# Fewer mask matmuls in the self-attention scores, and filler matmuls that keep TensorE's clock up in the projections and at the start of attention

A Trainium2 kernel in raw Bass, reviewed for correctness before it was run.

## The reference

~~~python
import numpy as np
import jax
import jax.numpy as jnp
def _softmax(x, axis=-1):
    return jax.nn.softmax(x, axis=axis)
def _gelu(x):
    return jax.nn.gelu(x, approximate=True)
def _silu(x):
    return jax.nn.silu(x)
def _sigmoid(x):
    return jax.nn.sigmoid(x)
def _layernorm(x, axis=-1, eps=1e-05):
    m = jnp.mean(x, axis=axis, keepdims=True)
    v = jnp.var(x, axis=axis, keepdims=True)
    return (x - m) / jnp.sqrt(v + eps)
def _scatter_add(tgt, idx, src, axis=0):
    return tgt.at[idx].add(src)
def _segment_sum(src, seg, n):
    return jax.ops.segment_sum(src, seg, n)
kernel_name = 'mk_decoder_preln_d1_seqx_r4_a88e6a'
def setup_inputs(seed: int=0):
    np.random.seed(seed)
    _w = jnp.asarray
    def _rec_inputs():
        import jax
        import jax.numpy as jnp
        _rk = jax.random.key(seed)
        x = -0.0002928 + 1 * jax.random.normal(jax.random.fold_in(_rk, 1), (4, 512, 256), jnp.float32)
        _lenS = 512 - jax.random.randint(jax.random.fold_in(_rk, 7), (4,), 0, max(1, 512 // 4) + 1, jnp.int32)
        _lenS2 = 1024 - jax.random.randint(jax.random.fold_in(_rk, 8), (4,), 0, max(1, 1024 // 4) + 1, jnp.int32)
        _ctx_768P = jax.random.normal(jax.random.fold_in(_rk, 11), (4, 16, 192), jnp.float32)
        _ctx_768c = jax.random.dirichlet(jax.random.fold_in(_rk, 511), 0.3 * jnp.ones((16,), jnp.float32), (4, 1024))
        _ctx_768t = jnp.einsum('bsk,bkd->bsd', _ctx_768c, _ctx_768P)
        _ctx_768t = _ctx_768t * jax.lax.rsqrt(jnp.mean(jnp.square(_ctx_768t)) + 1e-12) * 0.953939
        ctx_768 = 2.09791e-05 + 1.00001 * (_ctx_768t + 0.3 * jax.random.normal(jax.random.fold_in(_rk, 611), (4, 1024, 192), jnp.float32))
        return (x, ctx_768)
    x, ctx_768 = _rec_inputs()
    def _L0_attn_setup():
        import jax, jax.numpy as jnp
        import numpy as np
        EMBED_DIM = 256
        NUM_HEADS = 16
        HEAD_DIM = EMBED_DIM // NUM_HEADS
        B, N = (2, 512)
        BIAS_S = 32
        def _interp_matrix(n, s):
            pos = jnp.arange(n, dtype=jnp.float32) * ((s - 1) / (n - 1))
            i0 = jnp.floor(pos).astype(jnp.int32)
            i1 = jnp.minimum(i0 + 1, s - 1)
            frac = pos - i0.astype(jnp.float32)
            rows = jnp.arange(n)
            M = jnp.zeros((n, s), dtype=jnp.float32)
            M = M.at[rows, i0].add(1.0 - frac).at[rows, i1].add(frac)
            return M
        key = jax.random.key(seed)
        ks = jax.random.split(key, 12)
        std = 0.02
        d = {'x': jax.random.normal(ks[0], (B, N, EMBED_DIM), dtype=jnp.float32), 'Wq': jax.random.normal(ks[1], (EMBED_DIM, EMBED_DIM), dtype=jnp.float32) * std, 'bq': jnp.zeros((EMBED_DIM,), dtype=jnp.float32), 'Wk': jax.random.normal(ks[2], (EMBED_DIM, EMBED_DIM), dtype=jnp.float32) * std, 'bk': jnp.zeros((EMBED_DIM,), dtype=jnp.float32), 'Wv': jax.random.normal(ks[3], (EMBED_DIM, EMBED_DIM), dtype=jnp.float32) * std, 'bv': jnp.zeros((EMBED_DIM,), dtype=jnp.float32), 'Wo': jax.random.normal(ks[4], (EMBED_DIM, EMBED_DIM), dtype=jnp.float32) * std, 'bo': jnp.zeros((EMBED_DIM,), dtype=jnp.float32), 'gamma': jnp.ones((EMBED_DIM,), dtype=jnp.float32), 'beta': jnp.zeros((EMBED_DIM,), dtype=jnp.float32), 'rel_bias': jax.random.normal(ks[5], (NUM_HEADS, BIAS_S, BIAS_S), dtype=jnp.float32) * std}
        return d
    _L0_attn_all = _L0_attn_setup()
    _L0_attn_in = {k: v for k, v in _L0_attn_all.items() if k in ('Wq', 'bq', 'Wk', 'bk', 'Wv', 'bv', 'Wo', 'bo', 'gamma', 'beta', 'rel_bias')}
    del _L0_attn_all
    def _L0_xattn_setup():
        import jax, jax.numpy as jnp
        import numpy as np
        HEADS = 8
        DIM_HEAD = 128
        ATTN_MATRIX_SCALE = 1.5
        SCALE = DIM_HEAD ** (-0.5)
        def _split_heads(t):
            b, n, _ = t.shape
            t = t.reshape(b, n, HEADS, DIM_HEAD)
            return t.transpose(2, 0, 1, 3).reshape(HEADS, b * n, DIM_HEAD)
        key = jax.random.key(seed)
        ks = jax.random.split(key, 7)
        b, n, m = (2, 512, 512)
        qd, cd, inner = (256, 192, HEADS * DIM_HEAD)
        x = jax.random.normal(ks[0], (b, n, qd), dtype=jnp.float32)
        context = jax.random.normal(ks[1], (b, m, cd), dtype=jnp.float32)
        Wq = jax.random.normal(ks[2], (qd, inner), dtype=jnp.float32) * qd ** (-0.5)
        Wk = jax.random.normal(ks[3], (cd, inner), dtype=jnp.float32) * cd ** (-0.5)
        Wv = jax.random.normal(ks[4], (cd, inner), dtype=jnp.float32) * cd ** (-0.5)
        Wout = jax.random.normal(ks[5], (inner, qd), dtype=jnp.float32) * inner ** (-0.5)
        bout = jnp.zeros((qd,), dtype=jnp.float32)
        return {'x': x, 'context': context, 'Wq': Wq, 'Wk': Wk, 'Wv': Wv, 'Wout': Wout, 'bout': bout}
    _L0_xattn_all = _L0_xattn_setup()
    _L0_xattn_in = {k: v for k, v in _L0_xattn_all.items() if k in ('Wq', 'Wk', 'Wv', 'Wout', 'bout')}
    del _L0_xattn_all
    def _L0_ffn_setup():
        import jax, jax.numpy as jnp
        import numpy as np
        DIM = 256
        def _reference_tuple_inner(x, W_r, W_k, W_v, mu_r, mu_k):
            B, T, C = x.shape
            x_prev = jnp.concatenate([jnp.zeros((B, 1, C), x.dtype), x[:, :-1, :]], axis=1)
            xr = mu_r * x + (1.0 - mu_r) * x_prev
            xk = mu_k * x + (1.0 - mu_k) * x_prev
            r = jax.nn.sigmoid(jnp.einsum('btc,dc->btd', xr, W_r))
            k = jnp.einsum('btc,dc->btd', xk, W_k)
            k_act = jnp.square(jax.nn.relu(k))
            out = r * jnp.einsum('btc,dc->btd', k_act, W_v)
            new_state = x[:, -1, :]
            return (out, new_state)
        key = jax.random.key(seed)
        ks = jax.random.split(key, 6)
        B, T, C = (8, 512, DIM)
        x = jax.random.normal(ks[0], (B, T, C), dtype=jnp.float32)
        s = 1.0 / np.sqrt(C)
        W_r = jax.random.uniform(ks[1], (C, C), jnp.float32, -s, s)
        W_k = jax.random.uniform(ks[2], (C, C), jnp.float32, -s, s)
        W_v = jax.random.uniform(ks[3], (C, C), jnp.float32, -s, s)
        mu_r = jax.random.uniform(ks[4], (C,), jnp.float32)
        mu_k = jax.random.uniform(ks[5], (C,), jnp.float32)
        return {'x': x, 'W_r': W_r, 'W_k': W_k, 'W_v': W_v, 'mu_r': mu_r, 'mu_k': mu_k}
    _L0_ffn_all = _L0_ffn_setup()
    _L0_ffn_in = {k: v for k, v in _L0_ffn_all.items() if k in ('W_r', 'W_k', 'W_v', 'mu_r', 'mu_k')}
    del _L0_ffn_all
    return {'x': x, 'ctx_768': ctx_768, 'L0_attn_Wq': _L0_attn_in['Wq'], 'L0_attn_bq': _L0_attn_in['bq'], 'L0_attn_Wk': _L0_attn_in['Wk'], 'L0_attn_bk': _L0_attn_in['bk'], 'L0_attn_Wv': _L0_attn_in['Wv'], 'L0_attn_bv': _L0_attn_in['bv'], 'L0_attn_Wo': _L0_attn_in['Wo'], 'L0_attn_bo': _L0_attn_in['bo'], 'L0_attn_gamma': _L0_attn_in['gamma'], 'L0_attn_beta': _L0_attn_in['beta'], 'L0_attn_rel_bias': _L0_attn_in['rel_bias'], 'L0_xattn_Wq': _L0_xattn_in['Wq'], 'L0_xattn_Wk': _L0_xattn_in['Wk'], 'L0_xattn_Wv': _L0_xattn_in['Wv'], 'L0_xattn_Wout': _L0_xattn_in['Wout'], 'L0_xattn_bout': _L0_xattn_in['bout'], 'L0_ffn_W_r': _L0_ffn_in['W_r'], 'L0_ffn_W_k': _L0_ffn_in['W_k'], 'L0_ffn_W_v': _L0_ffn_in['W_v'], 'L0_ffn_mu_r': _L0_ffn_in['mu_r'], 'L0_ffn_mu_k': _L0_ffn_in['mu_k']}
def reference(x, ctx_768, L0_attn_Wq, L0_attn_bq, L0_attn_Wk, L0_attn_bk, L0_attn_Wv, L0_attn_bv, L0_attn_Wo, L0_attn_bo, L0_attn_gamma, L0_attn_beta, L0_attn_rel_bias, L0_xattn_Wq, L0_xattn_Wk, L0_xattn_Wv, L0_xattn_Wout, L0_xattn_bout, L0_ffn_W_r, L0_ffn_W_k, L0_ffn_W_v, L0_ffn_mu_r, L0_ffn_mu_k):
    import jax
    import jax.numpy as jnp
    def _L0_attn_ref(x, Wq, bq, Wk, bk, Wv, bv, Wo, bo, gamma, beta, rel_bias):
        import jax, jax.numpy as jnp
        import numpy as np
        EMBED_DIM = 256
        NUM_HEADS = 16
        HEAD_DIM = EMBED_DIM // NUM_HEADS
        B, N = (2, 512)
        BIAS_S = 32
        def _interp_matrix(n, s):
            pos = jnp.arange(n, dtype=jnp.float32) * ((s - 1) / (n - 1))
            i0 = jnp.floor(pos).astype(jnp.int32)
            i1 = jnp.minimum(i0 + 1, s - 1)
            frac = pos - i0.astype(jnp.float32)
            rows = jnp.arange(n)
            M = jnp.zeros((n, s), dtype=jnp.float32)
            M = M.at[rows, i0].add(1.0 - frac).at[rows, i1].add(frac)
            return M
        Bx, Nx, C = x.shape
        H, D = (NUM_HEADS, HEAD_DIM)
        scale = 1.0 / jnp.sqrt(jnp.float32(D))
        mu = jnp.mean(x, axis=-1, keepdims=True)
        var = jnp.mean(jnp.square(x - mu), axis=-1, keepdims=True)
        xn = (x - mu) * jax.lax.rsqrt(var + 1e-05) * gamma + beta
        q = (xn @ Wq.T + bq).reshape(Bx, Nx, H, D).transpose(0, 2, 1, 3)
        k = (xn @ Wk.T + bk).reshape(Bx, Nx, H, D).transpose(0, 2, 1, 3)
        v = (xn @ Wv.T + bv).reshape(Bx, Nx, H, D).transpose(0, 2, 1, 3)
        attn = jnp.einsum('bhnd,bhmd->bhnm', q, k) * scale
        M = _interp_matrix(Nx, BIAS_S)
        rel = jnp.einsum('ni,hij,mj->hnm', M, rel_bias, M)
        rel = rel.at[:, -1, :].set(0.0).at[:, :, -1].set(0.0)
        attn = attn + rel[None]
        mask = jnp.triu(jnp.ones((Nx, Nx), dtype=bool), k=1)
        attn = jnp.where(mask, -jnp.inf, attn)
        attn = jax.nn.softmax(attn, axis=-1)
        out = jnp.einsum('bhnm,bhmd->bhnd', attn, v)
        out = out.transpose(0, 2, 1, 3).reshape(Bx, Nx, C)
        out = out @ Wo.T + bo
        return out
    def _L0_xattn_ref(x, context, Wq, Wk, Wv, Wout, bout):
        import jax, jax.numpy as jnp
        import numpy as np
        HEADS = 8
        DIM_HEAD = 128
        ATTN_MATRIX_SCALE = 1.5
        SCALE = DIM_HEAD ** (-0.5)
        def _split_heads(t):
            b, n, _ = t.shape
            t = t.reshape(b, n, HEADS, DIM_HEAD)
            return t.transpose(2, 0, 1, 3).reshape(HEADS, b * n, DIM_HEAD)
        b, n, _ = x.shape
        qh = _split_heads(jnp.einsum('bnq,qi->bni', x, Wq))
        kh = _split_heads(jnp.einsum('bmc,ci->bmi', context, Wk))
        vh = _split_heads(jnp.einsum('bmc,ci->bmi', context, Wv))
        sim = jnp.einsum('hid,hjd->hij', qh, kh) * SCALE
        mean = jnp.mean(sim, axis=-1, keepdims=True)
        sim = (sim - mean) * ATTN_MATRIX_SCALE + mean
        attn = jax.nn.softmax(sim, axis=-1)
        out = jnp.einsum('hij,hjd->hid', attn, vh)
        out = out.reshape(HEADS, b, n, DIM_HEAD).transpose(1, 2, 0, 3)
        out = out.reshape(b, n, HEADS * DIM_HEAD)
        return jnp.einsum('bni,iq->bnq', out, Wout) + bout
    def _L0_ffn_ref(x, W_r, W_k, W_v, mu_r, mu_k):
        import jax, jax.numpy as jnp
        import numpy as np
        DIM = 256
        def _reference_tuple_inner(x, W_r, W_k, W_v, mu_r, mu_k):
            B, T, C = x.shape
            x_prev = jnp.concatenate([jnp.zeros((B, 1, C), x.dtype), x[:, :-1, :]], axis=1)
            xr = mu_r * x + (1.0 - mu_r) * x_prev
            xk = mu_k * x + (1.0 - mu_k) * x_prev
            r = jax.nn.sigmoid(jnp.einsum('btc,dc->btd', xr, W_r))
            k = jnp.einsum('btc,dc->btd', xk, W_k)
            k_act = jnp.square(jax.nn.relu(k))
            out = r * jnp.einsum('btc,dc->btd', k_act, W_v)
            new_state = x[:, -1, :]
            return (out, new_state)
        return _reference_tuple_inner(x, W_r, W_k, W_v, mu_r, mu_k)[0]
    x = x + _L0_attn_ref(_layernorm(x, axis=-1), L0_attn_Wq, L0_attn_bq, L0_attn_Wk, L0_attn_bk, L0_attn_Wv, L0_attn_bv, L0_attn_Wo, L0_attn_bo, L0_attn_gamma, L0_attn_beta, L0_attn_rel_bias)
    x = x + _L0_xattn_ref(_layernorm(x, axis=-1), ctx_768, L0_xattn_Wq, L0_xattn_Wk, L0_xattn_Wv, L0_xattn_Wout, L0_xattn_bout)
    x = x + _L0_ffn_ref(_layernorm(x, axis=-1), L0_ffn_W_r, L0_ffn_W_k, L0_ffn_W_v, L0_ffn_mu_r, L0_ffn_mu_k)
    return x
_drawn_inputs = setup_inputs
def setup_inputs(seed=0):
    import zlib
    import numpy as np
    out = dict(_drawn_inputs(seed))
    spreads = {'L0_attn_bq': (0.0, 0.8),
     'L0_attn_bk': (0.0, 2.0),
     'L0_attn_bv': (0.0, 0.301),
     'L0_attn_bo': (0.0, 0.1),
     'L0_attn_gamma': (1.0, 0.6),
     'L0_attn_beta': (0.0, 0.8),
     'L0_xattn_bout': (0.0, 0.1)}
    factors = {'L0_attn_Wq': 8.0,
     'L0_attn_Wk': 8.0,
     'L0_attn_Wv': 3.588,
     'L0_attn_rel_bias': 44.559,
     'L0_ffn_W_r': 3.356,
     'L0_ffn_mu_r': 7.049}
    for name, (base, spread) in spreads.items():
        noise = np.random.default_rng([zlib.crc32(name.encode()), seed]).standard_normal(out[name].shape)
        drawn = base * np.exp(spread * noise) if base else spread * noise
        out[name] = jnp.asarray(drawn.astype(out[name].dtype))
    for name, factor in factors.items():
        out[name] = (out[name] * factor).astype(out[name].dtype)
    return out
~~~

## The kernel before

This version passed the check below.

Parts that the change does not touch are left out, as marked.

~~~python
from contextlib import ExitStack
import numpy as np
import concourse.bass as bass
from concourse import mybir
ALU = mybir.AluOpType
ACT = mybir.ActivationFunctionType
AX = mybir.AxisListType
F32 = mybir.dt.float32
F32R = mybir.dt.float32r
P = 128
B, N, C = 4, 512, 256
T = B * N
NT = T // P
CH = C // P
EPS = 1e-5
SH, SD = 16, 16
BIAS_S = 32
QI = N // P
REL_ROWS = 2 * BIAS_S
STACK = REL_ROWS + 3 * SD
SLOT_ROWS = 2 * SD
PAIRS = SH // 2
PAIR_ROWS = 64
V_SPAN = QI * P + PAIR_ROWS
MASKED = -1e30
XH, XD = 8, 128
CD, M = 192, 1024
KEYS = B * M
TAIL = CD - P
LOGIT = 1.5 * XD ** -0.5
G = 8
GQ = T // G
BLK = 512
NB = KEYS // BLK
CHUNK = 1024
def flat(ap):
    return ap.rearrange("p a b -> p (a b)")
def decoder_layer(nc, a, out):
    with ExitStack() as ctx:
        x = ctx.enter_context(nc.sbuf_tensor("x", [P, NT, C], F32))
        ident = ctx.enter_context(nc.sbuf_tensor("ident", [P, P], F32))
        ctx_sum = ctx.enter_context(nc.sbuf_tensor("ctx_sum", [P, 2], F32))
        q_split = nc.dram_tensor("q_split", (C, 3, T), F32).ap()
        k_split = nc.dram_tensor("k_split", (C, 3, T), F32).ap()
        x2_split = nc.dram_tensor("x2_split", (G, P, 2, CH, GQ), F32).ap()
        ctx_split = nc.dram_tensor("ctx_split", (NB, P, 3, BLK), F32).ap()
        rel_split = nc.dram_tensor("rel_split", (SH, REL_ROWS, N), F32).ap()
        key_split = nc.dram_tensor("key_split", (REL_ROWS, N), F32).ap()
        k_shift = ctx.enter_context(nc.sbuf_tensor("k_shift", [P, XH], F32))
        x2_stored = [ctx.enter_context(nc.semaphore(f"x2_stored{g}")) for g in range(G)]
        with ExitStack() as keep:
            v_split = keep.enter_context(nc.sbuf_tensor("v_split", [P, NT, SH * SLOT_ROWS], F32R))
            streams = CrossStreams(nc, keep, a, ctx_split, v_split)
            with ExitStack() as until_finish:
                stacks = SelfStacks(nc, until_finish, v_split, q_split, k_split, rel_split, key_split)
                attn_late = until_finish.enter_context(nc.sbuf_tensor("attn_late", [P, B // 2, PAIRS, N], F32))
                self_projections(nc, a, x, ident, v_split, q_split, k_split, rel_split, key_split, stacks, attn_late)
                attn_early = until_finish.enter_context(nc.sbuf_tensor("attn_early", [P, B // 2, PAIRS, N], F32))
                attn_t = (attn_early, attn_late)
                wo_hi = until_finish.enter_context(nc.sbuf_tensor("wo_hi", [P, CH, C], F32R))
                wo_lo = until_finish.enter_context(nc.sbuf_tensor("wo_lo", [P, CH, C], F32R))
                self_attention(nc, a, x, ident, attn_t, wo_hi, wo_lo, stacks, ctx_split, ctx_sum)
                self_finish(nc, a, x, ident, attn_t, wo_hi, wo_lo, x2_split, x2_stored, ctx_sum, k_shift, streams)
            keys = [keep.enter_context(nc.sbuf_tensor(name, [P, KEYS], F32R)) for name in ("k_hi", "k_lo", "v_hi", "v_lo")]
            probs = keep.enter_context(nc.sbuf_tensor("xprobs", [P, 2, 2, KEYS], F32))
# ... lines 66 to 87 left out
class SelfStacks:
    SLOTS = 6
    STORES = B * CH * 2
    def __init__(self, nc, ctx, v_split, q_split, k_split, rel_split, key_split):
        def sb(name, shape, dt=F32):
            return ctx.enter_context(nc.sbuf_tensor(name, shape, dt))
        def sem(name):
            return ctx.enter_context(nc.semaphore(name))
# ... lines 96 to 111 left out
    def store_hi(self, sp, n):
        u = n % self.SLOTS
        sp.dma_start(self.stored_to(n)[0], self.stage_hi[:, u, :].bitcast(F32).rearrange(
            "p (a c) -> p a c", a=1).to_broadcast([P, 2, 512])).then_inc(self.stage_stored[u], 16)
    def store_lo(self, sp, n):
        u = n % self.SLOTS
        sp.dma_start(self.stored_to(n)[1], self.stage_lo[:, u, :].bitcast(F32)).then_inc(self.stage_stored[u], 16)
    def load_keys(self, sp):
        sp.dma_start(self.k_st[0:REL_ROWS].rearrange("r u k n -> r (u k) n").bitcast(F32),
                     self.key_split.rearrange("r (a n) -> r a n", a=1).to_broadcast([REL_ROWS, 6, N])).then_inc(self.keys_loaded, 16)
    def load_stacks(self, sp, n):
        p, b, u = n % PAIRS, n // PAIRS, n % 3
# ... lines 124 to 128 left out
        sp.dma_start(self.q_st[0:REL_ROWS, u].bitcast(F32),
                     self.rel_split[2 * p:2 * p + 2].rearrange("k r n -> r k n")).then_inc(self.stack_loaded[u], 16)
        for stack, split in zip((self.q_st, self.k_st), self.splits):
            sp.dma_start(stack[REL_ROWS:, u].bitcast(F32),
                         split[rows, :, cols].rearrange("(k d) j n -> (d j) k n", k=2)).then_inc(self.stack_loaded[u], 16)
    def load_v(self, sp, n):
        p, b, u = n % PAIRS, n // PAIRS, n % 2
# ... lines 136 to 139 left out
def self_projections(nc, a, x, ident, v_split, q_split, k_split, rel_split, key_split, stacks, attn_late):
    with ExitStack() as ctx:
        def sb(name, shape, dt=F32):
            return ctx.enter_context(nc.sbuf_tensor(name, shape, dt))
        def sem(name):
            return ctx.enter_context(nc.semaphore(name))
        TB = T // 512
        SLOTS = stacks.SLOTS
# ... lines 148 to 169 left out
        banks = ctx.enter_context(nc.psum_tensor("banks", [P, 8, 512], F32))
# ... lines 171 to 185 left out
        UNITS = [(tb, oh, w) for tb in range(TB) for oh in range(CH) for w in range(2)]
        EACH = len(UNITS) // TB
        FIRST, REST = slice(0, QI), slice(QI, NT)
        AUX = [("rel", p) for p in range(6)] + [("v", 0), ("v", 1), ("rel", 6), ("rel", 7)] + [("v", n) for n in range(2, NT // 2)]
        def aux_bank(kind, n):
            return banks[:, 5 + AUX.index((kind, n)) % 3, :]
        def v_parts(n):
            heads = v_split[:, 2 * n:2 * n + 2, :].rearrange("p t (h r) -> p (t h) r", r=SLOT_ROWS)
            return heads[:, :, 0:SD], heads[:, :, SD:]
        def by_head(bank):
            return bank.rearrange("p (h d) -> p h d", d=SD)
        @block.sync
        def _(sp):
# ... lines 199 to 205 left out
            with nc.allow_non_contiguous_dma(reason="a few per-channel vectors"):
# ... lines 207 to 209 left out
                sp.dma_start(bqk[:, 1, :], a["bk"].rearrange("(h p) -> p h", p=P)).then_inc(small_loaded, 16)
            sp.dma_start(bv_raw[:], a["bv"].rearrange("(a c) -> a c", a=1).to_broadcast([REL_ROWS, C])).then_inc(small_loaded, 16)
            sp.wait_ge(key_ready, 1)
            sp.dma_start(key_split, key_hi[:].bitcast(F32)).then_inc(key_stored, 16)
# ... lines 214 to 234 left out
        def _(pool):
            for q in range(4):
                pool.memset(lo_rows[BIAS_S * q:BIAS_S * (q + 1), :], -1.0 if q % 2 else 0.0).then_inc(lo_rows_ready, 1)
            pool.wait_ge(lo_rows_ready, 4)
            pool.memset(share[:].bitcast(F32), 1.0 / BIAS_S).then_inc(share_ready, 1)
            pool.wait_ge(share_ready, 1)
            pool.memset(flat(stacks.v_st[:]).bitcast(F32), 0.0).then_inc(zeroed, 1)
            pool.wait_ge(w_loaded, 48)
            pool.tensor_scalar(flat(w_raw[:, 0]), flat(w_raw[:, 0]), SD ** -0.5, None, ALU.mult).then_inc(w_scaled, 1)
            pool.wait_ge(zeroed, 1)
            for u in range(2):
                last = pool.memset(stacks.v_slots(u)[:, :, :, SLOT_ROWS:SLOT_ROWS + 1].bitcast(F32), 1.0)
            last.then_inc(v_padded, 1)
            for i, n in enumerate((1, 2, 0)):
                pool.wait_ge(w_hi_ready, i + 1)
                pool.tensor_tensor(flat(w_lo[:, n]), flat(w_raw[:, n]), flat(w_hi[:, n]).bitcast(F32),
                                   ALU.subtract).then_inc(w_lo_ready, 1)
# ... lines 252 to 258 left out
        def _(dve):
# ... lines 260 to 283 left out
            def rest_of_z(n):
                tb, h = n // CH, n % CH
                dve.wait_ge(z_hi_ready, n + 1)
                dve.tensor_tensor(z_lo[:, h, 512 * tb:512 * (tb + 1)], z_full[:, n % 2, :],
                                  z_hi[:, h, 512 * tb:512 * (tb + 1)].bitcast(F32), ALU.subtract).then_inc(z_lo_ready, 1)
# ... lines 289 to 350 left out
        def _(act):
# ... lines 352 to 361 left out
            def take_z(n):
# ... lines 363 to 368 left out
                act.activation(z_hi[:, h, 512 * tb:512 * (tb + 1)], banks[:, n % 2, :], ACT.Identity,
                               bias=beta[:, h:h + 1], scale=gamma[:, h:h + 1]).then_inc(z_hi_ready, 1)
            def round_pair(p):
                act.wait_ge(rel_done, p + 1)
# ... lines 373 to 375 left out
            def round_stage(n):
                tb, oh, w = UNITS[n]
                act.wait_ge(projected, n + 1)
                if n >= SLOTS:
                    act.wait_ge(stage_stored[n % SLOTS], 32 * (n // SLOTS))
                act.activation(stage_hi[:, n % SLOTS, :], banks[:, 2 + n % 3, :], ACT.Identity,
                               bias=bqk_scaled[:, w, oh:oh + 1]).then_inc(stage_hi_ready, 1)
            def round_v(n):
# ... lines 384 to 398 left out
            for n in (1, 2):
                act.copy(flat(w_hi[:, n]), flat(w_raw[:, n])).then_inc(w_hi_ready, 1)
            act.wait_ge(w_scaled, 1)
            act.copy(flat(w_hi[:, 0]), flat(w_raw[:, 0])).then_inc(w_hi_ready, 1)
            act.wait_ge(small_loaded, 16 * 5)
            for h in range(CH):
# ... lines 405 to 417 left out
            act.wait_ge(mask_loaded, 16)
            act.copy(stacks.mask[:], mask_raw[:])
            act.wait_ge(ident_loaded, 16)
            act.copy(stacks.ident_r[:], ident[:]).then_inc(stacks.const_ready, 1)
            for tb in range(TB):
                if tb >= 1:
# ... lines 424 to 435 left out
        def _(pe):
            def turn(tb):
                pe.wait_ge(y_ready, 4 * (tb + 1))
                for h in range(CH):
                    n = CH * tb + h
                    if n >= 2:
                        pe.wait_ge(z_hi_ready, n - 1)
                    for t in range(4):
                        last = pe.transpose(banks[:, n % 2, P * t:P * (t + 1)], y[:, (4 * tb + t) % 8, P * h:P * (h + 1)], ident[:])
                    last.then_inc(turned, 1)
            def take_aux(kind, n):
                at = AUX.index((kind, n)) - 3
                if at >= 0:
                    kind, n = AUX[at]
                    pe.wait_ge(rel_ready if kind == "rel" else v_lo_ready, n + 1)
            def interpolate(p):
                take_aux("rel", p)
                for i, rows in enumerate((rel_w_hi, rel_w_lo)):
                    last = pe.matmul(aux_bank("rel", p), rows[:, 2 * p:2 * p + 2].rearrange("i h r j -> i (h r j)"),
                                     key_hi[0:BIAS_S, :], start=i == 0, stop=i == 1)
                last.then_inc(rel_done, 1)
            def project(n):
                tb, oh, w = UNITS[n]
                if n % EACH == 0:
                    pe.wait_ge(z_lo_ready, CH * (tb + 1))
                if n >= 3:
                    pe.wait_ge(stage_lo_ready, n - 2)
                passes = [(ws, zs, h) for h in range(CH) for ws, zs in ((w_hi, z_hi), (w_hi, z_lo), (w_lo, z_hi))]
                for i, (ws, zs, h) in enumerate(passes):
                    last = pe.matmul(banks[:, 2 + n % 3, :], ws[:, w, h, P * oh:P * (oh + 1)],
                                     zs[:, h, 512 * tb:512 * (tb + 1)], start=i == 0, stop=i == len(passes) - 1)
                last.then_inc(projected, 1)
            def project_v(n):
                take_aux("v", n)
                bank = aux_bank("v", n)
                passes = [(ws, zs, h) for h in range(CH) for ws, zs in ((w_hi, z_hi), (w_lo, z_hi), (w_hi, z_lo))]
                for j in range(2):
                    t = 2 * n + j
                    pe.matmul(bank[:, C * j:C * (j + 1)], share[:], bv_rows[:], start=True, stop=False)
                    for i, (ws, zs, h) in enumerate(passes):
                        last = pe.matmul(bank[:, C * j:C * (j + 1)], zs[:, h, P * t:P * (t + 1)], ws[:, 2, h, :],
                                         start=False, stop=i == len(passes) - 1)
                last.then_inc(v_done, 1)
            pe.wait_ge(ident_loaded, 16)
            turn(0)
            pe.wait_ge(key_ready, 1)
            pe.wait_ge(rel_w_lo_ready, 1)
            for p in range(3):
                interpolate(p)
            pe.wait_ge(w_lo_ready, 3)
            for tb in range(TB):
                for n in range(EACH * tb, EACH * (tb + 1)):
                    project(n)
                for p in ((3, 4, 5), (6, 7), (), ())[tb]:
                    interpolate(p)
                if tb + 1 < TB:
                    turn(tb + 1)
                if tb == 0:
                    pe.wait_ge(share_ready, 1)
                    pe.wait_ge(bv_ready, 1)
                for n in range(2 * tb, 2 * tb + 2):
                    project_v(n)
TILE_AT = {3: 0, 0: 512, 2: 640, 1: 1024}
UNIT_TILES = [[(3, 0)], [(0, 0), (2, P)], [(1, 0)]]
TURN_BLOCKS = [[(i, 0) for i in range(4)], [(i, 1) for i in range(1, 4)] + [(3, 3)], [(2, 2), (3, 2)]]
HEAD_COLS = 1280
def self_attention(nc, a, x, ident, attn_t, wo_hi, wo_lo, stacks, ctx_split, ctx_sum):
    with ExitStack() as ctx:
        def sb(name, shape, dt=F32):
            return ctx.enter_context(nc.sbuf_tensor(name, shape, dt))
        def sem(name):
            return ctx.enter_context(nc.semaphore(name))
        def psum(name, shape):
            return ctx.enter_context(nc.psum_tensor(name, shape, F32))
        q_st, k_st, v_st, mask, ident_r = stacks.q_st, stacks.k_st, stacks.v_st, stacks.mask, stacks.ident_r
        stack_loaded, v_loaded = stacks.stack_loaded, stacks.v_loaded
        wo_raw, bo = sb("wo_raw", [P, CH, C]), sb("bo", [P, C])
        probs = sb("probs", [P, 2, 2, HEAD_COLS])
        pt_hi, pt_lo = sb("spt_hi", [P, 4, 512], F32R), sb("spt_lo", [P, 4, 512], F32R)
        ctx_in = sb("ctx_in", [P, 2, BLK])
        ctx_acc = sb("ctx_acc", [P, 2, BLK])
        ctx_out = sb("ctx_out", [P, 3, BLK], F32R)
        neg_max = sb("neg_max", [P, 2, QI, 2])
        s_ps = psum("s_ps", [P, 2, 2, 512])
        t_ps = psum("t_ps", [P, 3, 512])
        o_ps = psum("o_ps", [P, 512])
        scored, maxed, exped = sem("scored"), sem("maxed"), sem("exped")
        turned, pt_rounded, pt_ready = sem("turned"), sem("pt_rounded"), sem("pt_ready")
        weighed, attn_stored = sem("weighed"), sem("attn_stored")
        wo_loaded = sem("so_loaded")
        ctx_loaded, ctx_ready, ctx_stored, pool_self = sem("ctx_loaded"), sem("ctx_ready"), sem("ctx_stored"), sem("pool_self")
        block = ctx.enter_context(nc.Block())
        STEPS, STEPS_EACH = B * PAIRS, B // 2 * PAIRS
        LOADS = 16 * 3
        ROUND_OF = ((0, (0,)), (0, (1,)), (1, (0,)), (1, (1,)), (2, (0, 1)))
        ROUNDS = len(ROUND_OF)
        @block.sync
        def _(sp):
# ... lines 534 to 547 left out
            sp.dma_start(wo_raw[:], a["WoT"].rearrange("(h p) o -> p h o", p=P)).then_inc(wo_loaded, 16)
            sp.dma_start(bo[:], a["bo"].rearrange("(a c) -> a c", a=1).to_broadcast([P, C])).then_inc(wo_loaded, 16)
            for n in range(1, STEPS):
                if 3 <= n + 1 < STEPS:
# ... lines 552 to 557 left out
        def _(pool):
            chain = Chain(pool, pool_self)
            for b in range(NB):
                cols = slice(BLK * b, BLK * (b + 1))
                if b >= 1:
                    pool.wait_ge(ctx_ready, b)
# ... lines 564 to 575 left out
                if b == 0:
                    chain(pool.tensor_copy(ctx_acc[:], ctx_in[:]))
                else:
                    chain(pool.tensor_tensor(ctx_acc[:], ctx_acc[:], ctx_in[:], ALU.add))
                chain.wait()
                chain(pool.tensor_tensor(ctx_out[:, 1, :], ctx_in[:, 0, :], ctx_out[:, 0, :].bitcast(F32), ALU.subtract))
                chain.wait()
                pool.tensor_tensor(ctx_out[TAIL:, 2, :], ctx_in[TAIL:, 1, :], ctx_out[TAIL:, 2, :].bitcast(F32),
                                   ALU.subtract).then_inc(ctx_ready, 1)
                pool.wait_ge(ctx_ready, b + 1)
                pool.dma_start(ctx_split[b], ctx_out[:].bitcast(F32)).then_inc(ctx_stored, 16)
            pool.wait_ge(wo_loaded, 32)
            chain(pool.tensor_copy(flat(wo_hi[:]), flat(wo_raw[:])))
            chain.wait()
            pool.tensor_tensor(flat(wo_lo[:]), flat(wo_raw[:]), flat(wo_hi[:]).bitcast(F32), ALU.subtract)
            for t in range(NT):
                pool.tensor_tensor(x[:, t, :], x[:, t, :], bo[:], ALU.add)
            pool.wait_ge(ctx_stored, 16 * NB)
        @block.tensor
        def _(pe):
            def scores(n, u):
                if not 0 <= n < STEPS:
                    return
                q = 3 * n + u
                if q >= 2:
                    pe.wait_ge(exped, q - 1)
                if u == 0:
                    pe.wait_ge(stack_loaded[n % 3], LOADS * (n // 3 + 1))
                for k in range(2):
                    for i, c0 in UNIT_TILES[u]:
                        w = P * (i + 1)
                        bank = s_ps[:, q % 2, k if u < 2 else 0, :]
                        c = c0 if u < 2 else 256 * k
                        pe.matmul(bank[:, c:c + w], q_st[:, n % 3, k, P * i:P * (i + 1)], k_st[:, n % 3, k, 0:w], start=True, stop=False)
                        last = pe.matmul(bank[:, c + w - P:c + w], ident_r[:], mask[:], start=False, stop=True)
                last.then_inc(scored, 1)
            def turn(n, r):
                if not 0 <= n < STEPS:
                    return
                if r == 0:
                    pe.wait_ge(exped, 3 * n + 3)
                m = ROUNDS * n + r
                if m >= 3:
                    pe.wait_ge(pt_ready, m - 2)
                c, ks = ROUND_OF[r]
                for k in ks:
                    for j, (i, block_j) in enumerate(TURN_BLOCKS[c]):
                        at = TILE_AT[i] + P * block_j
                        last = pe.transpose(t_ps[:, m % 3, 256 * k * (c == 2) + P * j:256 * k * (c == 2) + P * (j + 1)],
                                            probs[:, n % 2, k, at:at + P], ident[:])
                last.then_inc(turned, 1)
            def weigh(n, r):
                if not 0 <= n < STEPS:
                    return
                m = ROUNDS * n + r
                c, ks = ROUND_OF[r]
                if r == 0 and n >= 1:
                    pe.wait_ge(attn_stored, n)
                if r == 0:
                    pe.wait_ge(v_loaded[n % 2], 16 * 2 * (n // 2 + 1))
                pe.wait_ge(pt_ready, m + 1)
                for k in ks:
                    runs = {0: [(0, 0, 512)], 1: [(1, 0, 384), (3, 384, 512)], 2: [(2, 256 * k, 256 * (k + 1))]}[c]
                    for j, c0, c1 in runs:
                        values = v_st[:, n % 2, QI * P * k + P * j:QI * P * k + P * (j + 1)]
                        for pt in (pt_hi, pt_lo):
                            last = pe.matmul(o_ps[:, P * j:], values, pt[:, m % 4, c0:c1],
                                             start=r == 0 and pt is pt_hi,
                                             stop=r == ROUNDS - 1 and k == 1 and pt is pt_lo)
                if r == ROUNDS - 1:
                    last.then_inc(weighed, 1)
            pe.wait_ge(stacks.const_ready, 1)
            pe.wait_ge(stacks.keys_loaded, 16)
            for n in range(-2, STEPS):
                turn(n, 4)
                weigh(n, 1)
                weigh(n, 2)
                scores(n + 2, 0)
                turn(n + 1, 0)
                turn(n + 1, 1)
                scores(n + 2, 1)
                weigh(n, 3)
                weigh(n, 4)
                turn(n + 1, 2)
                scores(n + 2, 2)
                turn(n + 1, 3)
                weigh(n + 1, 0)
        @block.scalar
        def _(act):
            def exponents(n, u):
                if not 0 <= n < STEPS:
                    return
                q = 3 * n + u
                act.wait_ge(maxed, q + 1)
                if u == 0 and n >= 2:
                    act.wait_ge(turned, ROUNDS * (n - 1))
                for k in range(2):
                    for i, c0 in UNIT_TILES[u]:
                        w = P * (i + 1)
                        bank = s_ps[:, q % 2, k if u < 2 else 0, :]
                        c = c0 if u < 2 else 256 * k
                        last = act.activation(probs[:, n % 2, k, TILE_AT[i]:TILE_AT[i] + w], bank[:, c:c + w], ACT.Exp,
                                              bias=neg_max[:, n % 2, i, k:k + 1])
                last.then_inc(exped, 1)
            def round_turned(n, r):
                if not 0 <= n < STEPS:
                    return
                m = ROUNDS * n + r
                act.wait_ge(turned, m + 1)
                act.copy(pt_hi[:, m % 4, :], t_ps[:, m % 3, :]).then_inc(pt_rounded, 1)
            def store(n):
                if n < 0:
                    return
                act.wait_ge(weighed, n + 1)
                act.copy(attn_t[n // STEPS_EACH][:, n // PAIRS % 2, n % PAIRS, :], o_ps[:]).then_inc(attn_stored, 1)
            for n in range(-2, STEPS):
                round_turned(n, 4)
# ... lines 693 to 701 left out
        def _(dve):
            def maxima(n, u):
# ... lines 704 to 706 left out
                dve.wait_ge(scored, q + 1)
                for i, c0 in UNIT_TILES[u]:
                    if u < 2:
                        rows = s_ps[:, q % 2, :, c0:c0 + P * (i + 1)]
                    else:
                        rows = s_ps[:, q % 2, 0, :].rearrange("p (k c) -> p k c", k=2)
                    last = dve.tensor_reduce(neg_max[:, n % 2, i, :], rows, AX.X, ALU.max, negate=True)
                last.then_inc(maxed, 1)
            def rest_of_turned(n, r):
# ... lines 716 to 733 left out
class CrossStreams:
    def __init__(self, nc, ctx, a, ctx_split, v_split):
        def sem(name):
            return ctx.enter_context(nc.semaphore(name))
# ... lines 738 to 744 left out
        self.wq_raw = ctx.enter_context(nc.sbuf_tensor("wq_raw", [P, CH * XD], F32))
        self.kv_raw = ctx.enter_context(nc.sbuf_tensor("kv_raw", [P, 4 * XD], F32))
        self.wo_raw = ctx.enter_context(nc.sbuf_tensor("wo_raw2", [P, C], F32))
# ... lines 748 to 763 left out
def self_finish(nc, a, x, ident, attn_t, w_hi, w_lo, x2_split, x2_stored, ctx_sum, k_shift, streams):
    with ExitStack() as ctx:
        def sb(name, shape, dt=F32):
            return ctx.enter_context(nc.sbuf_tensor(name, shape, dt))
        def sem(name):
            return ctx.enter_context(nc.semaphore(name))
# ... lines 770 to 778 left out
        a_ps = ctx.enter_context(nc.psum_tensor("so_a", [P, 2, SH * PAIR_ROWS], F32))
        r_ps = ctx.enter_context(nc.psum_tensor("so_r", [P, 3, 512], F32))
        mean_ps = ctx.enter_context(nc.psum_tensor("mean_ps", [P, 512], F32))
# ... lines 782 to 794 left out
        UNITS = [("turn", 0)]
# ... lines 796 to 799 left out
        UNITS += [("y", G - 2), ("y", G - 1)]
        def bank(kind, n):
            return r_ps[:, UNITS.index((kind, n)) % 3, :]
        @block.sync
# ... lines 804 to 814 left out
        def _(act):
# ... lines 816 to 821 left out
            def round_turned(t):
                if t < NT:
                    act.wait_ge(turned, t + 1)
                    if t >= 2:
                        act.wait_ge(projected, t - 1)
                    act.copy(flat(o_hi[:, t % 2]), bank("turn", t)[:, 0:C]).then_inc(hi_ready, 1)
            def take_root(b):
                act.wait_ge(var_ready, b + 1)
# ... lines 830 to 838 left out
            def round_y(g):
                act.wait_ge(y_turned, g + 1)
                if g >= 4:
                    act.wait_ge(x2_stored[g - 4], 16)
                act.copy(flat(xq_out[:, g % 4, 0]), bank("y", g)).then_inc(xq_hi, 1)
            copy_rest(0)
            copy_rest(1)
# ... lines 846 to 865 left out
        def _(dve):
            chain = Chain(dve, dve_self)
            def divide(t):
                if t < NT:
# ... lines 870 to 876 left out
                    dve.tensor_tensor(by_head(attn[:, t % 2, :]), by_head(total[:, t % 2, :]),
                                      inv_sums[:, t % 2].to_broadcast([P, SH, SD]), ALU.mult).then_inc(divided, 1)
            def rest_of_turned(t):
                if t < NT:
# ... lines 881 to 883 left out
            def add(t):
                dve.wait_ge(projected, t + 1)
                dve.tensor_tensor(x[:, t, :], x[:, t, :], bank("project", t)[:, 0:C], ALU.add).then_inc(added, 1)
            def moments(t):
                dve.wait_ge(added, t + 1)
# ... lines 889 to 930 left out
        def _(pe):
# ... lines 932 to 939 left out
            def take(kind, n):
                at = UNITS.index((kind, n)) - 3
                if at >= 0:
                    kind, n = UNITS[at]
                    pe.wait_ge(lo_ready if kind == "turn" else added if kind == "project" else xq_lo, n + 1)
            def turn(t):
                if t < NT:
# ... lines 947 to 991 left out
class ChannelMix:
    def __init__(self, nc, ctx, a, x, v_split, keys, probs, small):
        def sb(name, shape, dt=F32):
            return ctx.enter_context(nc.sbuf_tensor(name, shape, dt))
        def sem(name):
            return ctx.enter_context(nc.semaphore(name))
# ... lines 998 to 1026 left out
    def round_weights(self, act, n):
        act.wait_ge(self.loaded, 128)
        for h in range(CH):
            act.copy(self.w_hi[:, n, h, :], self.w_raw[n][h]).then_inc(self.w_hi_ready, 1)
    def rest_of_weights(self, dve, n):
        for h in range(CH):
            dve.wait_ge(self.w_hi_ready, CH * n + h + 1)
            dve.tensor_tensor(self.w_lo[:, n, h, :], self.w_raw[n][h], self.w_hi[:, n, h, :].bitcast(F32),
                              ALU.subtract).then_inc(self.w_ready, 1)
# ... lines 1036 to 1069 left out
    def rest_of_mixed(self, eng, m, n, done):
        eng.wait_ge(self.mix_rounded, 2 * n + 2 - m if n < CH else 4 * (n // CH) + 2 * (1 - m) + n % CH + 1)
        eng.tensor_tensor(self.part(n // CH, 1, m, n % CH), self.whole(m, n), self.part(n // CH, 0, m, n % CH).bitcast(F32),
                          ALU.subtract).then_inc(done, 1)
AHEAD_TILES, LAST_TILES = range(0, 3 * QI), range(3 * QI, NT)
PIECES = KEYS // (2 * P)
IS_CHUNK = ("A", "A+", "out", "Q+", "K+", "V+", "V", "MT")
# ... lines 1077 to 1095 left out
SCORES = {0: [("A", 0, 3)], 1: [("M", 0), ("I",)], 2: [("A", 1, 0)], 4: [("A", 1, 1)], 6: [("A", 1, 2)],
          8: [("A", 1, 3)], 9: [("M", 1)]}
EXPS = merged(exponents(0, 3), exponents(1, 10))
AHEAD = {7: [("Q+",)], 12: [("A+", 0, 0)], 14: [("A+", 0, 1)], 15: [("A+", 0, 2)]}
OUT = {10: [("out",)]}
STEP_1 = with_pieces(merged(SCORES, EXPS, AHEAD, {5: [("wkv",)], 9: [("wo",)]}))
LAST_1 = with_pieces(merged(SCORES, EXPS, AHEAD, {9: [("wo",)]}))
STEP = with_pieces(merged(SCORES, EXPS, AHEAD, OUT), [("O",)])
# ... lines 1104 to 1106 left out
AFTER = [("V+", 7), ("O",), ("V+", 6), ("A+", 1, 0), ("out",)]
# ... lines 1108 to 1116 left out
LAST_AFTER = [("O",), ("out",)]
BEFORE = [("wkv",), ("wq",), ("K+", 0), ("K+", 1), ("K+", 2), ("Q+",), ("K+", 3), ("A+", 0, 0), ("A+", 0, 1), ("A+", 0, 2),
# ... lines 1119 to 1121 left out
FIRST = chunks_in(BEFORE)
LOOPED = (G - 4) // 2
STEP_AT = [0, chunks_in(STEP_0)]
# ... lines 1125 to 1127 left out
AFTER_AT = STEP_AT[G] + chunks_in(STEP_8)
PER_HEAD = AFTER_AT + chunks_in(AFTER)
LAST_AT = [STEP_AT[G - 1], STEP_AT[G - 1] + chunks_in(LAST_7)]
LAST_AT.append(LAST_AT[1] + chunks_in(LAST_8))
ALL_CHUNKS = FIRST + (XH - 1) * PER_HEAD + LAST_AT[2] + chunks_in(LAST_AFTER)
# ... lines 1133 to 1157 left out
def cross_attention(nc, a, x, ident, x2_split, x2_stored, k_shift, streams, keys, probs, mix):
    with ExitStack() as ctx:
        def sb(name, shape, dt=F32):
            return ctx.enter_context(nc.sbuf_tensor(name, shape, dt))
        def sem(name):
            return ctx.enter_context(nc.semaphore(name))
# ... lines 1164 to 1179 left out
        s_ps = ctx.enter_context(nc.psum_tensor("xs_ps", [P, 2, CHUNK], F32))
        t_ps = ctx.enter_context(nc.psum_tensor("xt_ps", [P, 3, 2 * GQ], F32))
        o_ps = ctx.enter_context(nc.psum_tensor("xo_ps", [P, 512], F32))
# ... lines 1183 to 1199 left out
        KV_ORDER = [("K+", i) for i in range(4)] + [("V+", b) for b in (4, 5, 7, 6)] + [("V", b) for b in (1, 0, 3, 2)]
        def v_half(b, half, bank):
            k0 = BLK * b + BLK // 2 * half
            return slice(k0, k0 + BLK // 2), bank.rearrange("p (t w d) -> p t w d", w=2, d=XD)
# ... lines 1204 to 1260 left out
        def _(pool):
            pool.dma_start(bout[:], a["Xbout"].rearrange("(a c) -> a c", a=1).to_broadcast([P, C])).then_inc(bout_loaded, 16)
            pool.wait_ge(bout_loaded, 16)
            for t in range(NT):
# ... lines 1265 to 1274 left out
        def _(pe):
# ... lines 1276 to 1321 left out
            def run(items, h, g, s, par, chunk, chunk_par):
                n = 0
                for item in items:
# ... lines 1325 to 1366 left out
                    elif kind == "W":
# ... lines 1368 to 1371 left out
                        for j in range(2):
                            vs = slice(P * (2 * c + j), P * (2 * c + j + 1))
                            for m, (v, pt) in enumerate(((v_hi, pt_hi), (v_hi, pt_lo), (v_lo, pt_hi))):
                                last = pe.matmul(o_ps[:, 0:GQ], v[:, vs], pt[:, c % 3, GQ * j:GQ * (j + 1)],
                                                 start=c == 0 and j == 0 and m == 0,
                                                 stop=c == PIECES - 1 and j == 1 and m == 2)
                        last.then_inc(o_done if c == PIECES - 1 else weighed, 1)
            run_heads(pe, run)
        @block.scalar
        def _(act):
            def run(items, h, g, s, par, chunk, chunk_par):
                n = 0
                for item in items:
# ... lines 1385 to 1401 left out
                    elif kind == "O":
                        act.wait_ge(o_done, s - 1)
                        act.copy(o_hi[:], o_ps[:, 0:GQ]).then_inc(o_rounded, 1)
                    elif kind == "Q+":
                        act.wait_ge(filled, chunk + (n + 1))
                        act.copy(q_hi[:, 1 - par, :], s_ps[:, buf, 0:GQ]).then_inc(q_rounded, 1)
                    elif kind in ("K+", "V+", "V"):
                        if item == ("K+", 0):
                            act.wait_ge(shifted, h + 2)
                        act.wait_ge(kv_half, kv_count(item, h))
                        for half in range(2):
# ... lines 1413 to 1415 left out
                            if kind == "K+":
                                cols = slice(CHUNK * item[1] + BLK * half, CHUNK * item[1] + BLK * (half + 1))
                                act.activation(k_hi[:, cols], bank, ACT.Identity, bias=shift[:, 0:1]).then_inc(kv_rounded, 1)
                            else:
                                keys, products = v_half(item[1], half, bank)
# ... lines 1421 to 1444 left out
        def _(dve):
            chain = Chain(dve, mix.dve_self)
            def run(items, h, g, s, par, chunk, chunk_par):
                n = 0
                for item in items:
# ... lines 1450 to 1457 left out
                    elif kind == "M":
                        t = item[1]
                        dve.wait_ge(freed, chunk + n)
                        dve.tensor_reduce(neg_max[:, par, t:t + 1], chunk_max[:, t, :], AX.X, ALU.max,
                                          negate=True).then_inc(maxed, 1)
                    elif kind == "T":
                        c = item[1]
# ... lines 1465 to 1474 left out
                    elif kind == "O":
                        dve.wait_ge(o_rounded, s - 1)
                        dve.tensor_tensor(o_lo[:], o_ps[:, 0:GQ], o_hi[:].bitcast(F32), ALU.subtract).then_inc(o_ready, 1)
                    elif kind == "out":
                        dve.wait_ge(filled, chunk + (n + 1))
# ... lines 1480 to 1492 left out
                    elif kind in ("K+", "V+", "V"):
                        if item == ("K+", 0):
                            dve.wait_ge(shifted, h + 2)
                        for half in range(2):
# ... lines 1497 to 1502 left out
                            else:
# ... lines 1504 to 1507 left out
                                blocks_before = KV_ORDER.index(item) - 4
                                dve.wait_ge(v_rest_ready, (h if kind == "V" else h + 1) * 16 + (2 * blocks_before + half + 1))
                                last = dve.tensor_tensor(v_lo[:, keys].rearrange("p (t d) -> p t d", d=XD), products[:, :, 1, :],
                                                         rest, ALU.add)
# ... lines 1512 to 1547 left out
def channel_mix(nc, x, ident, out, mix):
    with ExitStack() as ctx:
        def sb(name, shape, dt=F32):
            return ctx.enter_context(nc.sbuf_tensor(name, shape, dt))
        def sem(name):
            return ctx.enter_context(nc.semaphore(name))
# ... lines 1554 to 1556 left out
        y_ps = ctx.enter_context(nc.psum_tensor("mix_y", [P, 2, N], F32))
        k_ps = ctx.enter_context(nc.psum_tensor("mix_k", [P, 2, N], F32))
        g_ps = ctx.enter_context(nc.psum_tensor("mix_g", [P, 2, 2 * C], F32))
        v_ps = ctx.enter_context(nc.psum_tensor("mix_v", [P, 2, 2 * C], F32))
# ... lines 1561 to 1566 left out
        EACH = QI // 2
        LAST = NT // 2 - EACH
# ... lines 1569 to 1689 left out
        def _(pe):
# ... lines 1691 to 1700 left out
            def keys(b):
                if b >= 1:
                    pe.wait_ge(mix.k_rest, CH * b + 1)
                for n in range(CH * b, CH * (b + 1)):
# ... lines 1705 to 1710 left out
                    last.then_inc(k_done, 1)
            def token_major(bank, u, w, hi, lo):
                for t in range(2):
                    rows = slice(P * (2 * u + t) % N, P * (2 * u + t) % N + P)
# ... lines 1715 to 1752 left out
def kernel(**inputs):
# ... lines 1754 to 1757 left out
    arrays = {
# ... lines 1759 to 1769 left out
        "interp_keys": np.tile(interpolation(), (2, 1)).astype(np.float32),
# ... lines 1771 to 1773 left out
    for name, value in arrays.items():
        value = np.ascontiguousarray(value)
        feed[f"in_{name}"] = value
        aps[name] = nc.dram_tensor(f"in_{name}", value.shape, mybir.dt.from_np(value.dtype), kind="ExternalInput").ap()
    out = nc.dram_tensor("out_x", (T, C), F32, kind="ExternalOutput").ap()
# ... lines 1779 to 1782 left out
~~~

## The change

The causal mask is now added with one strided matmul per PSUM bank instead of one per score tile. Only the first tile in a bank raises `start`; later tiles rely on the cleared written-bits to overwrite. Dummy matmuls (`keep_clock`) fill the stretches where TensorE would wait, before `project(3)`, at the end of the projections and around the first scores. They write PSUM banks that are free at that point, so the array stays at its warm clock when the real work arrives.

~~~diff
--- before.py
+++ after.py
@@ -475,8 +475,11 @@
                     for i, (ws, zs, h) in enumerate(passes):
                         last = pe.matmul(bank[:, C * j:C * (j + 1)], zs[:, h, P * t:P * (t + 1)], ws[:, 2, h, :],
                                          start=False, stop=i == len(passes) - 1)
                 last.then_inc(v_done, 1)
+            def keep_clock(count):
+                for _ in range(count):
+                    pe.matmul(banks[:, 1, :], w_hi[:, 1, 0, 0:P], flat(w_hi[:, 1]), start=True, stop=True)
             pe.wait_ge(ident_loaded, 16)
             turn(0)
             pe.wait_ge(key_ready, 1)
             pe.wait_ge(rel_w_lo_ready, 1)
@@ -484,8 +487,12 @@
                 interpolate(p)
             pe.wait_ge(w_lo_ready, 3)
             for tb in range(TB):
                 for n in range(EACH * tb, EACH * (tb + 1)):
+                    if n == 3:
+                        pe.wait_ge(z_hi_ready, CH)
+                        pe.wait_ge(w_hi_ready, 1)
+                        keep_clock(10)
                     project(n)
                 for p in ((3, 4, 5), (6, 7), (), ())[tb]:
                     interpolate(p)
                 if tb + 1 < TB:
@@ -494,12 +501,14 @@
                     pe.wait_ge(share_ready, 1)
                     pe.wait_ge(bv_ready, 1)
                 for n in range(2 * tb, 2 * tb + 2):
                     project_v(n)
+            keep_clock(12)
 TILE_AT = {3: 0, 0: 512, 2: 640, 1: 1024}
 UNIT_TILES = [[(3, 0)], [(0, 0), (2, P)], [(1, 0)]]
 TURN_BLOCKS = [[(i, 0) for i in range(4)], [(i, 1) for i in range(1, 4)] + [(3, 3)], [(2, 2), (3, 2)]]
 HEAD_COLS = 1280
+DIAGONALS = [slice(3, 4), slice(0, 4, 3), slice(1, 4, 2)]
 def self_attention(nc, a, x, ident, attn_t, wo_hi, wo_lo, stacks, ctx_split, ctx_sum):
     with ExitStack() as ctx:
         def sb(name, shape, dt=F32):
             return ctx.enter_context(nc.sbuf_tensor(name, shape, dt))
@@ -601,14 +610,17 @@
                     pe.wait_ge(exped, q - 1)
                 if u == 0:
                     pe.wait_ge(stack_loaded[n % 3], LOADS * (n // 3 + 1))
                 for k in range(2):
+                    bank = s_ps[:, q % 2, k if u < 2 else 0, :]
                     for i, c0 in UNIT_TILES[u]:
-                        w = P * (i + 1)
-                        bank = s_ps[:, q % 2, k if u < 2 else 0, :]
-                        c = c0 if u < 2 else 256 * k
-                        pe.matmul(bank[:, c:c + w], q_st[:, n % 3, k, P * i:P * (i + 1)], k_st[:, n % 3, k, 0:w], start=True, stop=False)
-                        last = pe.matmul(bank[:, c + w - P:c + w], ident_r[:], mask[:], start=False, stop=True)
+                        w, c = P * (i + 1), c0 if u < 2 else 256 * k
+                        pe.matmul(bank[:, c:c + w], q_st[:, n % 3, k, P * i:P * (i + 1)], k_st[:, n % 3, k, 0:w],
+                                  start=i == UNIT_TILES[u][0][0] and (u < 2 or k == 0), stop=False)
+                    if u < 2 or k == 1:
+                        diagonal = bank.rearrange("p (j c) -> p j c", c=P)[:, DIAGONALS[u], :]
+                        masks = mask[:].rearrange("p (j c) -> p j c", j=1).to_broadcast([P, (1, 2, 2)[u], P])
+                        last = pe.matmul(diagonal, ident_r[:], masks, start=False, stop=True)
                 last.then_inc(scored, 1)
             def turn(n, r):
                 if not 0 <= n < STEPS:
                     return
@@ -643,22 +655,31 @@
                                              start=r == 0 and pt is pt_hi,
                                              stop=r == ROUNDS - 1 and k == 1 and pt is pt_lo)
                 if r == ROUNDS - 1:
                     last.then_inc(weighed, 1)
+            def keep_clock(count):
+                for _ in range(count):
+                    pe.matmul(o_ps[:], q_st[:, 0, 0, 0:P], k_st[:, 0, 0, :], start=True, stop=True)
             pe.wait_ge(stacks.const_ready, 1)
             pe.wait_ge(stacks.keys_loaded, 16)
+            pe.wait_ge(stack_loaded[0], LOADS)
+            keep_clock(4)
             for n in range(-2, STEPS):
                 turn(n, 4)
                 weigh(n, 1)
                 weigh(n, 2)
                 scores(n + 2, 0)
                 turn(n + 1, 0)
                 turn(n + 1, 1)
                 scores(n + 2, 1)
+                if n == -2:
+                    keep_clock(4)
                 weigh(n, 3)
                 weigh(n, 4)
                 turn(n + 1, 2)
                 scores(n + 2, 2)
+                if n == -2:
+                    keep_clock(6)
                 turn(n + 1, 3)
                 weigh(n + 1, 0)
         @block.scalar
         def _(act):
~~~

## The check

The check is the build for the chip, then a run in the instruction-level simulator with its race detector on. The run must end, and the outputs must be finite and agree with the reference within bounds. The ways it can end:

A. it passes
B. a data race: two accesses to the same memory (SBUF, PSUM or DRAM) that nothing orders, a PSUM bank conflict among them
C. a semaphore race: a wait that different increments can meet, or an increment or clear that is not ordered with a wait and can change what the wait sees
D. deadlock or hang: instructions wait on each other for ever, whether the build finds the cycle, the simulator stops, or the run times out
E. NaN or inf turns up in an output or on the way
F. wrong values: finite, but they differ from the reference by more than the check allows
G. a read of memory that was never written or still holds another tile's data, or an access out of bounds
H. the build refuses the kernel: no space, an operand or instruction that the hardware rules do not allow, or a check of the builder such as low-precision accumulation
I. the chip stops the program with an error

## The review, before the run

**Score tiles and mask: columns.**
- `u=0`: one tile of 512 columns, diagonal at 384. `slice(3, 4)` picks block 3.
- `u=1`: tile 0 occupies 0:128 with its diagonal in block 0. Tile 2 occupies 128:512 with its diagonal at 384, block 3. `slice(0, 4, 3)` picks blocks 0 and 3.
- `u=2`: k=0 has its diagonal at 128, k=1 at 384. `slice(1, 4, 2)` picks blocks 1 and 3.
- Output `[P, 2, P]` matches the broadcast mask `[P, 2, P]`. This needs strided slices to round their count up, and a zero step in the moving operand; both look ordinary.

**Written-bits.** The Trainium skill (PSUM — Partial Sum Buffer) says a `start` matmul clears the bits of the whole 2 KiB bank over the quadrants it writes. Every tile here has 128 output partitions, so all four quadrants are covered.
- For `u=1`, tile 2 with `start=False` finds clear bits in 128:512 and overwrites.
- For `u=2`, k=1 does the same in 256:512.
- The mask matmul then finds the bits set and adds.
- `last` is always bound before `last.then_inc(scored, 1)`, which still fires once per unit.
- Bank reuse is still guarded by `pe.wait_ge(exped, q - 1)`.

**Filler in the projections.** It writes `banks[:, 1, :]`.
- Before `project(3)`, `z_hi_ready >= 2` means ACT has read z 0 and 1 out of banks 0 and 1. `w_hi_ready >= 1` is the copy of `w_hi[:, 1]`, first in `for n in (1, 2)`.
- The later `turn(1)` overwrites the bank on the same engine, in order.
- For `keep_clock(12)` at the end, `project(12)` waited for `z_lo_ready >= 8`, which follows `z_hi_ready` 8. Bank 1's last reader is therefore done.
- `w_hi` is released only after the block. Earlier code already relies on block ends: Pool's `x` additions carry no increment yet are read in the next block.

**Filler in attention: output.** `o_ps` is first used for real by `weigh(0, 0)` with `start=True`, later on the same engine. ACT reads it only after `weighed`.

**Filler in attention: operands.** This place deserves the least trust. The filler always reads slot 0: `q_st[:, 0, 0, 0:P]` and `k_st[:, 0, 0, :]`.
- The first load is covered by `pe.wait_ge(stack_loaded[0], LOADS)`, 48 from three DMAs. `scores(0, 0)` needed it anyway, so there is no new deadlock.
- The slots rotate by `n % 3`, so step 3 refills slot 0. SP issues that load in this block.
- The wait is not shown. The natural release is the end of step 0's scores, `scored >= 3`, because `scores(0, 2)` was the last reader of slot 0 until now.
- On PE's trip n = -2 the order is `scores(0, 0)`, `scores(0, 1)`, `keep_clock(4)`, `scores(0, 2)`, `keep_clock(6)`. The third `scored` increment fires at the end of `scores(0, 2)`, before the six fillers.
- SP may then start `load_stacks(3)`. It writes `q_st[0:REL_ROWS, 0]` and rows `REL_ROWS:` of both stacks in slot 0, while the six matmuls still read those bytes.
- The fillers carry no increment. A wait on `maxed` or `exped` of step 0 would not order them either.
- Only a wait on a later PE event, such as `weighed >= 1`, would close this. That would defeat the point of three slots.
- The filler result is discarded, so values would survive, but the unordered read and write remain.
- The first two fillers are safe, since `scored` is at most 2 there.

**Numerics.** The same products and the same mask are summed; no new rounding.

Chances: A 22, B 63, C 2, D 1, E 1, F 4, G 1, H 5, I 1.

Forecast: B

## The result

The version failed with a data race.

~~~text
RaceCondition: Single-core race (core 0)
WRITE(q_st) without proper synchronization with prior op READ(q_st) which is PE instruction #305, but this WRITE is only synchronized with PE instructions through #299. The current op is SDMA packets on HWDGE queue of SP (qSPDynamicHW) engines 0,1,2,3,4,5,6,7,8,9,10,11,12,13,14,15 (#54 on engine 0).
Prior Instruction I-1317 :  PE Matmult out=[dt.float32@o_ps_set:[[512, 128], [1, 512]]] in=[dt.float32r@k_st_set:[[3072, 112], [1, 512]], dt.float32r@q_st_set:[[3072, 112], [1, 128]]] start_tensor_calc=True stop_tensor_calc=True tile_size=(128, 128) tile_position=(0, 0) 
Current Instruction I-892 :  SP DMACopy wait:S[scored]>=3 out=[dt.float32@q_st_set:[[3072, 64], [512, 2], [1, 512]]] in=[dt.float32@rel_split_set+196608:[[512, 64], [32768, 2], [1, 512]]] queue=qSPDynamicHW mode=Copy oob_is_err=True cce_op=AluOpType.bypass single_packet=False ant_dge_precooked=False  update:S[stack_loaded0]+=16
~~~

## The repair

A later version passed the same check. Against the failing version:

~~~diff
--- before.py
+++ after.py
@@ -652,23 +652,23 @@
                         values = v_st[:, n % 2, QI * P * k + P * j:QI * P * k + P * (j + 1)]
                         for pt in (pt_hi, pt_lo):
                             last = pe.matmul(o_ps[:, P * j:], values, pt[:, m % 4, c0:c1],
                                              start=r == 0 and pt is pt_hi,
                                              stop=r == ROUNDS - 1 and k == 1 and pt is pt_lo)
                 if r == ROUNDS - 1:
                     last.then_inc(weighed, 1)
             def keep_clock(count):
                 for _ in range(count):
-                    pe.matmul(o_ps[:], q_st[:, 0, 0, 0:P], k_st[:, 0, 0, :], start=True, stop=True)
+                    pe.matmul(o_ps[:].rearrange("p (j c) -> p j c", c=P), ident_r[:],
+                              mask[:].rearrange("p (j c) -> p j c", j=1).to_broadcast([P, 4, P]), start=True, stop=True)
             pe.wait_ge(stacks.const_ready, 1)
+            keep_clock(4)
             pe.wait_ge(stacks.keys_loaded, 16)
-            pe.wait_ge(stack_loaded[0], LOADS)
-            keep_clock(4)
             for n in range(-2, STEPS):
                 turn(n, 4)
                 weigh(n, 1)
                 weigh(n, 2)
                 scores(n + 2, 0)
                 turn(n + 1, 0)
                 turn(n + 1, 1)
                 scores(n + 2, 1)
                 if n == -2:
~~~

## Why

**The fault.** The change adds a reader of a rotating buffer after the event that releases it. The filler always reads slot 0 of the stacks: `pe.matmul(o_ps[:], q_st[:, 0, 0, 0:P], k_st[:, 0, 0, :], start=True, stop=True)`. The slots rotate by `n % 3`, so the load for step 3 writes slot 0 again. Of PE's work, that load waits only for step 0's scores.

**Order of events.** PE's loop begins at n = -2, where the `turn` and `weigh` calls return at once. What remains, in code order, is:
1. `scores(0, 0)`, first `scored` increment;
2. `scores(0, 1)`, second;
3. `keep_clock(4)`;
4. `scores(0, 2)`, third;
5. `keep_clock(6)`.

The third increment comes with the mask matmul that ends `scores(0, 2)`. The six fillers follow it and carry no increment. SP's wait is therefore met while those six may still be reading slot 0.

**The message agrees.**
- The write waits for `S[scored]>=3` and updates `stack_loaded0`.
- Its source offset is 196608. One head of `rel_split` is 64 × 512 = 32768 elements, so the offset is head 6, which is `2 * p` with p = 3. This is the load for step 3, and 3 % 3 is slot 0.
- It covers 64 partitions, so it is the write of `self.q_st[0:REL_ROWS, u]` in `load_stacks`.
- The prior op writes all 512 columns of `o_ps` from `q_st` and `k_st`, with start and stop both true. Only the filler has that form.
- It is PE #305, and the write is ordered through #299. The difference is 6, the count in `keep_clock(6)`.

The two earlier filler groups precede the third increment, so that wait covers them. Before the change `scores(0, 2)` was the last reader of slot 0 in step 0, and `scored >= 3` was a full release.

**The repair.** The filler now multiplies `ident_r[:]` by a fourfold broadcast of `mask[:]`. Both are written by ACT in the previous block before `const_ready`, and PE waits for `const_ready` first. No line shown writes them later. The read of the slot is gone, so this is a cure and not a silencing: `keep_clock(6)` still runs after the third increment but touches nothing that a load refills.

The `rearrange` of `o_ps` only fits the output to four blocks of 128. Moving the first `keep_clock(4)` up, and dropping `pe.wait_ge(stack_loaded[0], LOADS)`, follow from the new operands. They are not what removes the race, and `scores(0, 0)` still has its own wait for that load.

The merged mask matmuls, the shared `start` and the projection fillers are unchanged in the version that passed, so none of them was a fault under this check.

**Not settled.** The run stopped at the write of `q_st`. The same load also writes rows `REL_ROWS:` of slot 0 in both stacks, which the fillers read too. Those would presumably have been reported as well, but that was not run.

## On a chip

Probably only the checker objects. A filler that read half-replaced bytes would leave a wrong product in `o_ps`, but `weigh(0, 0)` comes later on PE and overwrites all 512 columns with `start=True` before ACT reads the bank after `weighed`. This rests on the code; the Trainium skill (SBUF — State Buffer) adds that engine and DMA accesses use separate ports and cannot contend, and no chip run is shown.

## The review in hindsight

The forecast was right, and so was the cause. The deciding step was to place the filler against the release: "The third `scored` increment fires at the end of `scores(0, 2)`, before the six fillers." The wait itself was not printed. It was inferred from the last reader before the change, and the message confirmed it as `scored>=3`. The review also separated the two safe filler groups from the unsafe one by the value of `scored`, which the gap from #299 to #305 supports.

One step was too strong: "Only a wait on a later PE event, such as `weighed >= 1`, would close this. That would defeat the point of three slots." The repair orders nothing and instead gives the filler operands that no load refills. Even among waits, the fourth `scored` increment, from `scores(1, 0)` on the next PE trip, already follows the six fillers and comes much sooner than `weighed` (not run).

## What to carry to other kernels

When a change adds a reader to a rotating buffer, find the wait that lets the next fill begin and check that the new read is ordered before the increment that meets it. Later instructions on the same engine are not covered by an earlier instruction's increment. A discarded result does not excuse the read: the race detector judges the access, not the use of the value. For filler work, prefer operands that are written once, behind a wait the engine already has, and check the output bank separately.
